# Chunked gated cross-attention with group norm, then a mixture-of-experts layer

A Trainium2 kernel in raw Bass, and a series of changes to it. Each change is traced through the code, then its result is given.

The kernel handles eight batches of 256 tokens in a software pipeline: while batch `b - 1` passes through the router and experts, later batches go through scores, states and normalisation. The tensor engine writes eight PSUM banks, most of which serve several purposes in turn. The scalar and vector engines split fp32 results into a high and a low fp16 part for three-product matmuls, Pool prepares masks, weighted values and roots, and SP moves most of the data. The gates are processed in two halves of four batches, by `gate_tokens`, `softplus`, `gate_rows`, `factors`, `turn_factors` and `token_factors`. Each engine runs its own instruction stream, and counting semaphores with explicit `wait_ge` values order every hand-over between engines.

## The inputs

The reference program's inputs, by name, type and shape:

~~~text
x: float32 [8, 256, 128]
ctx_1024: float32 [8, 256, 128]
L0_xattn_Wi_w: float32 [8, 384]
L0_xattn_Wi_b: float32 [8]
L0_xattn_Wf_w: float32 [8, 384]
L0_xattn_Wf_b: float32 [8]
L0_xattn_gn_w: float32 [128]
L0_xattn_gn_b: float32 [128]
L0_ffn_router_w: float32 [128, 8]
L0_ffn_w1: float32 [8, 128, 128]
L0_ffn_w2: float32 [8, 128, 128]
L0_ffn_shared_gate_up: float32 [128, 256]
L0_ffn_shared_down: float32 [128, 128]
L0_ffn_shared_gate_w: float32 [128, 1]
~~~

## The kernel

This version passes the check below. Parts that the changes do not touch are left out, as marked.

~~~python
import numpy as np
from contextlib import ExitStack
import concourse.bass as bass
from concourse import mybir
B, S, D = 8, 256, 128
H, HD = 8, 16
E = 8
P = 128
C = 64
NT = B * S // P
TPB = S // P
NC = S // C
VW = HD + 1
HW = H * VW
BH = B * H
GRP = 4
NG = NT // GRP
HB = B // 2
HR = HB * H
EPS = 1e-5
NEG = -1e30
K_ID, K_BLK, K_TRI, K_IOTA, K_ONE, K_EPS, K_HALF = 0, 128, 136, 200, 208, 209, 210
K_MASK = K_HALF + 16
K_COLS = K_MASK + H * VW
def xattn_moe(nc, x_d, ctx_d, wi_d, wf_d, bi_d, bf_d, gnw_d, gnb_d, router_d, gate_d, w1_d, w2_d, gu_d,
              down_d, const_d, sel_d, m_scratch, out_d):
    f32, f16, u32 = mybir.dt.float32, mybir.dt.float16, mybir.dt.uint32
    ALU, ACT, AX = mybir.AluOpType, mybir.ActivationFunctionType, mybir.AxisListType
    ctx = ExitStack()
    with ctx:
        def sb(name, shape, dt=f32):
            return ctx.enter_context(nc.sbuf_tensor(name, shape, dt))
        def sem(name):
            return ctx.enter_context(nc.semaphore(name))
# ... lines 35 to 76 left out
        T_G, T_EM, T_WQ, T_WK = 0, 2, 4, 6
# ... lines 78 to 125 left out
        bank = [ctx.enter_context(nc.psum_tensor(f"bank{i}", [P, 512], f32)) for i in range(8)]
# ... lines 127 to 139 left out
            "qT_done", "kT_done", "qT_hi", "kT_hi", "qT_lo", "kT_lo"))
        qT_copied = sem("qT_copied")
        v_hi, v_lo = sem("v_hi"), sem("v_lo")
        wgT_done, wg_split = sem("wgT_done"), sem("wg_split")
        gates_done, gtok_ready, gateT_done = sem("gates_done"), sem("gtok_ready"), sem("gateT_done")
        abs_ready, ln_ready, act_chain = sem("abs_ready"), sem("ln_ready"), sem("act_chain")
        m_ready, negR_ready, md_ready, fac_ready = sem("m_ready"), sem("negR_ready"), sem("md_ready"), \
            sem("fac_ready")
        tokT_done, tok_ready = sem("tokT_done"), sem("tok_ready")
        w1_in, w1_hi, w1_lo = sem("w1_in"), sem("w1_hi"), sem("w1_lo")
        dve_chain, pool_chain = sem("dve_chain"), sem("pool_chain")
        expo0_ready = sem("expo0_ready")
        kw_ready, expo_ready, decay_ready, xg_ready = sem("kw_ready"), sem("expo_ready"), \
            sem("decay_ready"), sem("xg_ready")
        scores_done, ct_ready, ct_hi, ct_lo = sem("scores_done"), sem("ct_ready"), sem("ct_hi"), sem("ct_lo")
        state_done, cst_ready, intra_done, inter_done, y_ready = sem("state_done"), sem("cst_ready"), \
            sem("intra_done"), sem("inter_done"), sem("y_ready")
        last_ready = sem("last_ready")
        vc_ready, back_copied, cT_hi = sem("vc_ready"), sem("back_copied"), sem("cT_hi")
        yw_ready, sq_ready, ve_ready, rstd_ready = sem("yw_ready"), sem("sq_ready"), sem("ve_ready"), \
            sem("rstd_ready")
        x2_ready, ve2_ready, rs2_ready, xn_ready = sem("x2_ready"), sem("ve2_ready"), sem("rs2_ready"), \
            sem("xn_ready")
        xnT_done, xnT_hi, xnT_lo = sem("xnT_done"), sem("xnT_hi"), sem("xnT_lo")
        logits_done, lg_ready, lm_ready, ex_ready, comb_ready = sem("logits_done"), sem("lg_ready"), \
            sem("lm_ready"), sem("ex_ready"), sem("comb_ready")
        combT_done, cT_ready = sem("combT_done"), sem("cT_ready")
        hid_done, cb_done, silu_ready, hc_ready, down_done = sem("hid_done"), sem("cb_done"), \
            sem("silu_ready"), sem("hc_ready"), sem("down_done")
        yT_ready, back_done, ob_ready = sem("yT_ready"), sem("back_done"), \
            sem("ob_ready")
        x_v = x_d.rearrange("b (t p) d -> p (b t) d", p=P)
        c_v = ctx_d.rearrange("b (t p) d -> p (b t) d", p=P)
        o_v = out_d.rearrange("b (t p) d -> p (b t) d", p=P)
        HSESS = E // 2 + 1
        block = ctx.enter_context(nc.Block())
        def store(sp, b):
            if b < B - 1:
                sp.wait_ge(ob_ready, b + 1)
            else:
                sp.wait_ge(last_ready, 1)
            sp.dma_start(o_v[:, b * TPB:(b + 1) * TPB, :], ob[:, b % 2]).then_inc(out_done[b % 2], 16)
        def normalise(dve, g):
            dve.wait_ge(rstd1_ready, g + 1)
            for t in range(g * GRP, (g + 1) * GRP):
                ins = nc.vector.tensor_scalar(q[:, t], xs[:, t], mv1[:, t, 0:1], rs1[:, t:t + 1],
                                              ALU.subtract, ALU.mult)
            ins.then_inc(q_ready, 1)
        def m_copy(eng, hf):
            r = slice(hf * HR, (hf + 1) * HR)
# ... lines 190 to 211 left out
        QBANK = (bank[0], bank[1], bank[5], bank[5])
        CBANK = (bank[2], bank[3], bank[2], bank[6])
        @block.sync
        def _(sp):
# ... lines 216 to 230 left out
            def q_planes(b):
                g = b * TPB // GRP
                sp.wait_ge(zeros_set, 2)
                sp.wait_ge(qT_hi, g + 1)
                sp.wait_ge(qT_lo, g + 1)
                if b >= 2:
                    sp.wait_ge(scores_done, TPB * (b - 1))
                for h in range(H):
                    r = slice(h * HD, (h + 1) * HD)
                    sp.dma_start(qblk[r, b % 2, :, h, :], qT2[r, :, b * S:(b + 1) * S])\
                        .then_inc(q_in[b % 2], 16)
            q_planes(0)
            q_planes(1)
            sp.dma_start(w1[:, 0:E, :], w1_d.rearrange("e d f -> d e f")).then_inc(w1_in, 16)
            sp.dma_start(w1[:, E:E + 2, :], gu_d.rearrange("d (g f) -> d g f", g=2)).then_inc(w1_in, 16)
            sp.dma_start(w2[:, 0:E, :], w2_d.rearrange("e f d -> f e d")).then_inc(ffn_in, 16)
            sp.dma_start(w2[:, E, :], down_d).then_inc(ffn_in, 16)
            sp.dma_start(wr[:, 0:E], router_d).then_inc(ffn_in, 16)
            sp.dma_start(wr[:, E:E + 1], gate_d).then_inc(ffn_in, 16)
            sp.dma_start(sel[:, :, :], sel_d).then_inc(ffn_in, 16)
            for b in range(B):
                if b == 1:
                    m_copy(sp, 1)
                if b + 2 < B:
# ... lines 255 to 262 left out
            for k in range(2):
                sp.wait_ge(out_done[k], 16 * (B // 2))
        @block.gpsimd
        def _(pool):
            G = nc.gpsimd
# ... lines 268 to 273 left out
            G.memset(qblk[:, 1].rearrange("p a h s -> p (a h s)").bitcast(f32), 0.0).then_inc(zeros_set, 1)
            pool.wait_ge(consts_in, 16)
            def inverse_root(g):
                pool.wait_ge(var1_ready, g + 1)
                s = slice(g * GRP, (g + 1) * GRP)
                G.tensor_tensor(rs1[:, s], ve1[:, s], neghalf[:, 0:GRP], ALU.pow).then_inc(rstd1_ready, 1)
            def values_low(g):
                pool.wait_ge(v_hi, g + 1)
                a = slice(g * GRP, (g + 1) * GRP)
                G.tensor_tensor(v2[:, 1, a, :, 0:HD], vc[:, a].rearrange("p t (h d) -> p t h d", h=H),
                                v2[:, 0, a, :, 0:HD], ALU.subtract).then_inc(v_lo, 1)
            def masked_g(b):
                if b >= 2:
                    pool.wait_ge(ct_ready, TPB * (b - 1))
                if b == HB:
                    pool.wait_ge(tok_ready, 2)
                for t in range(TPB if b >= 1 else 1):
                    ins = mask_tile(G, b, t)
                ins.then_inc(pool_chain, 1)
            def exponent(b):
                k = b % 2
                pool.wait_ge(pool_chain, b + 1)
                pool.wait_ge(m_in[k], 32 * (b // 2 + 1))
                minus_m(G, k, slice(0, TPB if b >= 1 else 1)).then_inc(expo_ready, 1)
            def weighted_values(b):
                k = b % 2
                pool.wait_ge(vc_ready, b * TPB // GRP + 1)
                if b >= 2:
                    pool.wait_ge(state_done, b - 1)
                for v in range(4):
                    a = b * TPB + (1 if v == 3 else 0)
                    G.tensor_tensor(
                        kw[:, k, v, :, 0:HD], vc[:, a].rearrange("p (h d) -> p h d", h=H),
                        tok[:, T_WK + v, b, :].rearrange("p (h o) -> p h o", o=1).to_broadcast([P, H, HD]),
                        ALU.mult)
                G.tensor_copy(kw[:, k, :, :, HD], tok[:, T_WK:T_WK + 4, b, :]).then_inc(kw_ready, 1)
            def residual_bias(b):
                if b >= 2:
                    pool.wait_ge(x2_ready, b - 1)
                for t in range(TPB):
                    ins = G.tensor_tensor(xg[:, b % 2, t], xs[:, b * TPB + t], gnb[:, :], ALU.add)
                ins.then_inc(xg_ready, 1)
            def times_weight(b):
                pool.wait_ge(y_ready, b + 1)
                if b >= 1:
                    pool.wait_ge(x2_ready, b)
                G.tensor_tensor(yw[:, :, :].rearrange("p t (h d) -> p t h d", h=H), y[:, :, :, 0:HD],
                                gnw[:, :].rearrange("p (o h d) -> p o h d", o=1, h=H)
                                .to_broadcast([P, TPB, H, HD]), ALU.mult).then_inc(yw_ready, 1)
            def head_root(b):
                pool.wait_ge(ve_ready, b + 1)
                G.tensor_tensor(rstd[:, :], ve[:, :], neghalf, ALU.pow).then_inc(rstd_ready, 1)
            def token_root(b):
                pool.wait_ge(ve2_ready, b + 1)
                G.tensor_tensor(rs2[:, :], ve2[:, :], neghalf[:, 0:TPB], ALU.pow).then_inc(rs2_ready, 1)
            def finish(b):
                pool.wait_ge(back_copied, b + 1)
                G.tensor_tensor(ob[:, b % 2], ob[:, b % 2], x2[:, b % 2], ALU.add).then_inc(ob_ready, 1)
            inverse_root(0)
            inverse_root(1)
            inverse_root(2)
            pool.wait_ge(gn_in, 32)
            residual_bias(0)
            pool.wait_ge(tok_ready, 1)
            masked_g(0)
            weighted_values(0)
            exponent(0)
            inverse_root(3)
            masked_g(1)
            values_low(0)
            exponent(1)
            weighted_values(1)
            pool.wait_ge(w1_hi, 1)
            G.tensor_tensor(w12[:, 1], w1[:, :, :], w12[:, 0], ALU.subtract).then_inc(w1_lo, 1)
            times_weight(0)
            head_root(0)
            residual_bias(1)
            token_root(0)
            masked_g(2)
            exponent(2)
            values_low(1)
            weighted_values(2)
            for b in range(1, B):
                if b + 2 < B:
                    masked_g(b + 2)
                    exponent(b + 2)
                times_weight(b)
                if b + 1 < B:
                    residual_bias(b + 1)
                head_root(b)
                if b >= 2:
                    finish(b - 2)
                if b + 2 < B:
                    weighted_values(b + 2)
                token_root(b)
                if b % 2 == 0 and b // 2 + 1 < NG:
                    values_low(b // 2 + 1)
            finish(B - 2)
        @block.scalar
        def _(act):
            A = nc.scalar
            A.preload_act_table_set("natural_log_exp_and_others")
            def values_high(g):
                act.wait_ge(vc_ready, g + 1)
                a = slice(g * GRP, (g + 1) * GRP)
                A.copy(v2[:, 0, a, :, 0:HD], vc[:, a].rearrange("p t (h d) -> p t h d", h=H)).then_inc(v_hi, 1)
            def ctx_high(g):
                s = slice(g * GRP * P, (g + 1) * GRP * P)
                act.wait_ge(kT_done, g + 1)
                A.copy(kT2[:, 0, s], CBANK[g][:, :]).then_inc(kT_hi, 1)
            def q_high(g):
                s = slice(g * GRP * P, (g + 1) * GRP * P)
                act.wait_ge(qT_done, g + 1)
                A.copy(qT2[:, 0, s], QBANK[g][:, :]).then_inc(qT_hi, 1)
            def q_copy(g):
                s = slice(g * GRP * P, (g + 1) * GRP * P)
                act.wait_ge(qT_lo, g + 1)
                A.copy(qT[:, s], QBANK[g][:, :]).then_inc(qT_copied, 1)
            def softplus(hf):
                r = slice(hf * HR, (hf + 1) * HR)
                act.wait_ge(gatew_in, 64)
                act.wait_ge(gateT_done, hf + 1)
                A.activation(absf[r, :], bank[6][r, S:2 * S], ACT.Abs, bias=bf[r, :]).then_inc(abs_ready, 1)
                act.wait_ge(abs_ready, hf + 1)
                A.activation(ef[r, :], absf[r, :], ACT.Exp, scale=-1.0).then_inc(act_chain, 1)
                act.wait_ge(act_chain, hf + 1)
                A.activation(lf[r, :], ef[r, :], ACT.Ln, bias=one[r, :]).then_inc(ln_ready, 1)
            def factors(hf):
                r = slice(hf * HR, (hf + 1) * HR)
                act.wait_ge(negR_ready, hf + 1)
                for n in range(NC - 1):
                    A.activation(wk[r, n, 0:(n + 1) * C], gg[r, 0:(n + 1) * C], ACT.Exp,
                                 bias=negR[r, n:n + 1])
                    A.activation(wq[r, (n + 1) * C:(n + 2) * C], mm[r, (n + 1) * C:(n + 2) * C],
                                 ACT.Exp, bias=mm[r, (n + 1) * C - 1:(n + 1) * C], scale=-1.0)
                act.wait_ge(md_ready, hf + 1)
                A.activation(em[r, :], md[r, :], ACT.Exp, scale=-1.0).then_inc(fac_ready, 1)
            def decay(b):
                act.wait_ge(expo_ready, b + 1)
                if b == 0:
                    act.wait_ge(expo0_ready, 1)
                f = dd[:, b % 2].rearrange("p t h i -> p (t h i)")
                A.activation(f, f, ACT.Exp).then_inc(decay_ready, 1)
            def ct_high(b):
                k = b % 2
                act.wait_ge(ct_ready, TPB * (b + 1))
                if b >= 2:
                    act.wait_ge(intra_done, TPB * (b - 1))
                A.copy(ct2[:, k, 0].rearrange("p t h i -> p (t h i)"),
                       ct[:, k].rearrange("p t h i -> p (t h i)")).then_inc(ct_hi, 1)
            def xn_high(b):
                act.wait_ge(xnT_done, b + 1)
                A.copy(xnT2[:, 0], pX[:, 0:S]).then_inc(xnT_hi, 1)
            def router_exp(b):
                act.wait_ge(lm_ready, b + 1)
                A.activation(ex[:, :, :], lm[:, :, :], ACT.Exp).then_inc(ex_ready, 1)
            def silu(b, s):
                n = HSESS * b + s
                act.wait_ge(hid_done, n + 1)
                if n >= 2:
                    act.wait_ge(hc_ready, n - 1)
                w = 2 * S if s < HSESS - 1 else S
                A.activation(hh[:, n % 2].rearrange("p e s -> p (e s)")[:, 0:w], pH[n % 2][:, 0:w],
                             ACT.Silu).then_inc(silu_ready, 1)
# ... lines 438 to 446 left out
            factors(0)
            act.wait_ge(m_out, 16)
            m_rows(act, 0)
            m_rows(act, 1)
            q_high(2)
            ctx_high(3)
            decay(0)
            act.wait_ge(ones_set, 6)
            values_high(0)
            q_copy(2)
            ct_high(0)
            act.wait_ge(w1_in, 32)
            A.copy(w12[:, 0], w1[:, :, :]).then_inc(w1_hi, 1)
            decay(1)
            q_high(3)
            def cT_high(b):
                act.wait_ge(combT_done, b + 1)
                A.copy(cT2[0:E + 1, :], pX[0:E + 1, S:2 * S]).then_inc(cT_hi, 1)
            def experts_sum(b):
                act.wait_ge(down_done, HSESS * (b + 1))
                A.copy(yT[:, :], pY[:, 0:S]).then_inc(yT_ready, 1)
            def back_copy(b):
                act.wait_ge(back_done, b + 1)
                if b >= 2:
                    act.wait_ge(out_done[b % 2], 16 * (b // 2))
                A.copy(ob[:, b % 2].rearrange("p t d -> p (t d)"), pY[:, 0:S]).then_inc(back_copied, 1)
            def square(b):
                act.wait_ge(y_ready, b + 1)
                A.activation(sq[:, :, :], y[:, :, :, 0:HD].rearrange("p t h d -> p (t h) d"), ACT.Square)\
                    .then_inc(sq_ready, 1)
            square(0)
            ct_high(1)
            q_copy(3)
            values_high(1)
            softplus(1)
            xn_high(0)
            factors(1)
            decay(2)
            for b in range(1, B + 1):
                f = b - 1
                if f >= 1:
                    experts_sum(f - 1)
                if b < B:
                    square(b)
                router_exp(f)
                A.preload_act_table_set("silu_and_others")
# ... lines 493 to 498 left out
                    ct_high(b + 1)
                silu(f, 2)
                if b % 2 == 0 and b // 2 + 1 < NG:
                    values_high(b // 2 + 1)
                silu(f, 3)
                silu(f, 4)
                if b < B:
                    A.preload_act_table_set("natural_log_exp_and_others")
                    xn_high(b)
                if b + 2 < B:
                    decay(b + 2)
            experts_sum(B - 1)
        @block.tensor
        def _(pe):
            PAIR = ((0, 0), (1, 0), (0, 1))
            pe.wait_ge(consts_in, 16)
            def turn_ctx(g):
                pe.wait_ge(ctx_in[g], 16)
                for t in range(GRP):
                    ins = pe.transpose(CBANK[g][:, t * P:(t + 1) * P], cx[:, g * GRP + t], ident)
                ins.then_inc(kT_done, 1)
            def turn_q(g):
                pe.wait_ge(q_ready, g + 1)
                for t in range(GRP):
                    ins = pe.transpose(QBANK[g][:, t * P:(t + 1) * P], q[:, g * GRP + t, :], ident)
                ins.then_inc(qT_done, 1)
            def gates(g):
                pe.wait_ge(qT_lo, g + 1)
                pe.wait_ge(kT_lo, g + 1)
                for t in range(g * GRP, (g + 1) * GRP):
                    o = bank[4][:, t * 16:(t + 1) * 16]
                    s = slice(t * P, (t + 1) * P)
                    for j, src in enumerate((qT2, kT2)):
                        for i, (u, v) in enumerate(PAIR):
                            ins = pe.matmul(o, src[:, u, s], wg2[:, v, j],
                                            start=(i + j == 0), stop=(i == 2 and j == 1))
                return ins
            def keep_busy(n):
                for i in range(n):
                    pe.matmul(bank[2][:, :], kT2[:, 0, 0:P], kT2[:, 0, 0:512], start=True, stop=True)
            def turn_gates(hf):
                n = hf + 1
                pe.wait_ge(gtok_ready, n)
                for i in range(2):
                    for t in range(TPB):
                        ins = pe.transpose(bank[6][0:n * HR, (i * TPB + t) * P:(i * TPB + t + 1) * P],
                                           gtok[:, i, t, 0:n * HB].rearrange("p b h -> p (b h)"), ident)
                ins.then_inc(gateT_done, 1)
            def turn_factors(hf):
                r = slice(hf * HR, (hf + 1) * HR)
                pe.wait_ge(fac_ready, hf + 1)
                pe.wait_ge(md_ready, hf + 1)
                if hf:
                    pe.wait_ge(tok_ready, hf)
                parts = [gg[r, 0:P], gg[r, P:S], em[r, 0:P], em[r, P:S], wq[r, 0:P], wq[r, P:S],
                         wk[r, 0, 0:P], wk[r, 1, 0:P], wk[r, 2, 0:P], wk[r, 2, P:S]]
                for i, part in enumerate(parts):
                    ins = pe.transpose(bank[7][:, i * HR:(i + 1) * HR], part, ident[r, r])
                ins.then_inc(tokT_done, 1)
            def scores(b, t):
                k = b % 2
                pe.wait_ge(q_in[k], 16 * H * (b // 2 + 1))
                if b == 0:
                    pe.wait_ge(qT_copied, t + 1)
                if b >= 1:
                    pe.wait_ge(ct_ready, TPB * (b - 1) + t + 1)
                for i, (u, v) in enumerate(PAIR):
                    for half in range(2):
                        n = 2 * t + half
                        a = b * S + n * C
                        ins = pe.matmul(pS[t][half * C:(half + 1) * C, :], kT2[:, u, a:a + C],
                                        qblk[:, k, v, :, n * C:(n + 1) * C],
                                        start=(i == 0), stop=(i == 2))
                ins.then_inc(scores_done, 1)
            def states(b):
                k = b % 2
                pe.wait_ge(kw_ready, b + 1)
                if b >= 1:
                    pe.wait_ge(y_ready, b)
                pe.matmul(pC[:, 0:3 * HW], cx[:, b * TPB], kw[:, k, 0:3].rearrange("p n h v -> p (n h v)"),
                          start=True, stop=False)
                pe.matmul(pC[:, 2 * HW:3 * HW], cx[:, b * TPB + 1], kw[:, k, 3].rearrange("p h v -> p (h v)"),
                          start=False, stop=True).then_inc(state_done, 1)
            def intra(b, t, hs):
                k = b % 2
                if t == 0 and hs[0] == 0:
                    pe.wait_ge(ct_lo, b + 1)
                    pe.wait_ge(v_lo, b * TPB // GRP + 1)
                    if b >= 1:
                        pe.wait_ge(y_ready, b)
                for h in hs:
                    for i, (u, v) in enumerate(PAIR):
                        for half in range(2):
                            r = slice(half * C, (half + 1) * C)
                            ins = pe.matmul(pP[r, t * HW + h * VW:t * HW + (h + 1) * VW],
                                            ct2[r, k, u, t, h, :], v2[r, v, b * TPB + t, h, :],
                                            start=(i == 0), stop=(i == 2))
                if hs[-1] == H - 1:
                    ins.then_inc(intra_done, 1)
            LOW, HIGH = range(H // 2), range(H // 2, H)
            def inter(b):
                k = b % 2
                pe.wait_ge(cst_ready, b + 1)
                for n in range(1, NC):
                    t, half = n // 2, n % 2
                    a = b * S + n * C
                    ins = pe.matmul(pC[half * C:(half + 1) * C, t * HW:(t + 1) * HW], qT[:, a:a + C],
                                    cst[:, k, n - 1].rearrange("p h v -> p (h v)"), start=True, stop=True)
                ins.then_inc(inter_done, 1)
            def xn_turn(b):
                pe.wait_ge(xn_ready, b + 1)
                pe.wait_ge(ct_ready, TPB * min(b + 2, B))
                for t in range(TPB):
                    ins = pe.transpose(pX[:, t * P:(t + 1) * P], xn[:, t], ident)
                ins.then_inc(xnT_done, 1)
            def logits(b):
                pe.wait_ge(xnT_lo, b + 1)
                for t in range(TPB):
                    s = slice(t * P, (t + 1) * P)
                    for i, (u, v) in enumerate(PAIR):
                        ins = pe.matmul(pX[:, S + t * (E + 1):S + (t + 1) * (E + 1)], xnT2[:, u, s], wr2[:, v],
                                        start=(i == 0), stop=(i == 2))
                ins.then_inc(logits_done, 1)
            def comb_turn(b):
# ... lines 623 to 625 left out
                ins.then_inc(combT_done, 1)
            def hidden(b, s):
                n = HSESS * b + s
                if n >= 2:
                    pe.wait_ge(silu_ready, n - 1)
                    if (n - 2) % HSESS == HSESS - 1:
                        pe.wait_ge(hc_ready, n - 1)
                for j in range(2):
                    for i, (u, v) in enumerate(PAIR):
                        ins = pe.matmul(pH[n % 2][:, j * S:(j + 1) * S], w12[:, u, 2 * s + j], xnT2[:, v],
                                        start=(i == 0), stop=(i == 2))
                ins.then_inc(hid_done, 1)
            def weights(b, s):
                n = HSESS * b + s
                if s == 0:
                    pe.wait_ge(cT_ready, b + 1)
                if n >= 1:
                    pe.wait_ge(hc_ready, n)
                for j in range(2 if s < HSESS - 1 else 1):
                    ins = pe.matmul(pB[:, j * S:(j + 1) * S], sel[:, 2 * s + j], cT2[:, :],
                                    start=True, stop=True)
                ins.then_inc(cb_done, 1)
            def down(b, s):
                n = HSESS * b + s
                pe.wait_ge(hc_ready, n + 1)
                if s == 0 and b >= 1:
                    pe.wait_ge(back_copied, b)
                for j in range(2 if s < HSESS - 1 else 1):
                    e = 2 * s + j
                    ins = pe.matmul(pY[:, 0:S], w2[:, e], hc[:, n % 2, j], start=(e == 0), stop=(e == E))
                ins.then_inc(down_done, 1)
            def back(b):
                pe.wait_ge(yT_ready, b + 1)
                for t in range(TPB):
                    ins = pe.transpose(pY[:, t * P:(t + 1) * P], yT[:, t * P:(t + 1) * P], ident)
                ins.then_inc(back_done, 1)
            turn_ctx(0)
            turn_q(0)
# ... lines 664 to 672 left out
            pe.wait_ge(wg_split, 1)
            gates(0)
            gates(1).then_inc(gates_done, 1)
            turn_gates(0)
            scores(0, 0)
            scores(0, 1)
            turn_factors(0)
            turn_q(2)
            turn_ctx(3)
            keep_busy(16)
            states(0)
            scores(1, 0)
            scores(1, 1)
            inter(0)
            intra(0, 0, range(H))
            intra(0, 1, range(H))
            pe.wait_ge(qT_copied, 3)
            turn_q(3)
            states(1)
            keep_busy(4)
            gates(2)
            gates(3).then_inc(gates_done, 1)
            turn_gates(1)
            inter(1)
            intra(1, 0, range(H))
            xn_turn(0)
            intra(1, 1, range(H))
            logits(0)
            pe.wait_ge(w1_lo, 1)
            pe.wait_ge(qT_copied, NG)
            for b in range(1, B + 1):
                f = b - 1
                ahead = b + 1 < B
                hidden(f, 0)
                if b == 1:
                    pe.wait_ge(md_ready, 2)
                hidden(f, 1)
                if b == 1:
                    turn_factors(1)
                if f >= 1:
                    back(f - 1)
                if ahead:
                    scores(b + 1, 0)
                comb_turn(f)
                if ahead:
                    states(b + 1)
                hidden(f, 2)
                if b == 1:
                    pe.wait_ge(tok_ready, 2)
                weights(f, 0)
                if ahead:
                    scores(b + 1, 1)
                weights(f, 1)
                down(f, 0)
                hidden(f, 3)
                weights(f, 2)
                down(f, 1)
                hidden(f, 4)
                if ahead:
                    inter(b + 1)
                weights(f, 3)
                down(f, 2)
                if ahead:
                    intra(b + 1, 0, LOW)
                if b < B:
                    xn_turn(b)
                if ahead:
                    intra(b + 1, 0, HIGH)
                weights(f, 4)
                down(f, 3)
                if ahead:
                    intra(b + 1, 1, LOW)
                down(f, 4)
                if ahead:
# ... lines 747 to 751 left out
        def _(dve):
            V = nc.vector
# ... lines 754 to 758 left out
            def settle(n=None):
                dve.wait_ge(dve_chain, chain[0] if n is None else n)
            def link(ins):
                step(ins)
                settle()
# ... lines 764 to 771 left out
            def moments(g, n):
# ... lines 773 to 776 left out
                s = slice(g * GRP, (g + 1) * GRP)
                V.tensor_scalar(ve1[:, s], mv1[:, s, 1], EPS, None, ALU.add).then_inc(var1_ready, 1)
            def ctx_low(g):
                s = slice(g * GRP * P, (g + 1) * GRP * P)
                dve.wait_ge(kT_hi, g + 1)
                V.tensor_tensor(kT2[:, 1, s], CBANK[g][:, :], kT2[:, 0, s], ALU.subtract).then_inc(kT_lo, 1)
            def q_low(g):
                s = slice(g * GRP * P, (g + 1) * GRP * P)
                dve.wait_ge(qT_hi, g + 1)
                V.tensor_tensor(qT2[:, 1, s], QBANK[g][:, :], qT2[:, 0, s], ALU.subtract)\
                    .then_inc(qT_lo, 1)
            def gate_tokens(hf):
                dve.wait_ge(gates_done, hf + 1)
                src = bank[4][:, 0:2 * H * NT].rearrange("p (b t g h) -> p b t g h", b=B, t=TPB, g=2)
                bs = slice(hf * HB, (hf + 1) * HB)
                for i in range(2):
                    for t in range(TPB):
                        ins = V.tensor_copy(gtok[:, i, t, bs], src[:, bs, t, i, :])
                ins.then_inc(gtok_ready, 1)
            def gate_rows(hf):
                r = slice(hf * HR, (hf + 1) * HR)
                gi, gf = bank[6][r, 0:S], bank[6][r, S:2 * S]
                dve.wait_ge(abs_ready, hf + 1)
                dve.wait_ge(gatew_in, 64)
                link(V.tensor_scalar(mf[r, :], gf, bf[r, :], 0.0, ALU.add, ALU.min))
                dve.wait_ge(ln_ready, hf + 1)
                link(V.tensor_tensor_scan(csum[r, :], mf[r, :], lf[r, :], 0.0, ALU.add, ALU.subtract))
                link(V.scalar_tensor_tensor(gg[r, :], gi, bi[r, :], csum[r, :], ALU.add, ALU.subtract))
                V.tensor_tensor_scan(mm[r, :], gg[r, :], gg[r, :], -3e38, ALU.max, ALU.max)\
                    .then_inc(m_ready, 1)
                dve.wait_ge(m_ready, hf + 1)
                V.tensor_scalar(negR[r, :], mm[r, C - 1::C], -1.0, None, ALU.mult).then_inc(negR_ready, 1)
                V.tensor_tensor(md[r, :], csum[r, :], mm[r, :], ALU.add).then_inc(md_ready, 1)
            def token_factors(hf):
                dve.wait_ge(tokT_done, hf + 1)
                V.tensor_copy(tok[:, :, hf * HB:(hf + 1) * HB].rearrange("p i b h -> p i (b h)"),
                              bank[7][:, 0:10 * HR].rearrange("p (i r) -> p i r", i=10)).then_inc(tok_ready, 1)
                dve.wait_ge(tok_ready, hf + 1)
            def centre(g):
                dve.wait_ge(ctx_in[g], 16)
# ... lines 817 to 819 left out
                V.scalar_tensor_tensor(vc[:, a].rearrange("p t (h d) -> p (t h) d", h=H), over(vsum[:, hs], HD),
                                       -1.0 / HD, x, ALU.mult, ALU.add).then_inc(vc_ready, 1)
            V.memset(qblk[:, 0].rearrange("p a h s -> p (a h s)").bitcast(f32), 0.0).then_inc(zeros_set, 1)
            moments(0, stats(0))
# ... lines 824 to 851 left out
            def scores_decay(b, t):
                k = b % 2
                dve.wait_ge(decay_ready, b + 1)
                dve.wait_ge(scores_done, TPB * b + t + 1)
                V.scalar_tensor_tensor(ct[:, k, t].rearrange("p h i -> p (h i)"), pS[t][:, :],
                                       HD ** -0.5, dd[:, k, t].rearrange("p h i -> p (h i)"),
                                       ALU.mult, ALU.mult).then_inc(ct_ready, 1)
            def states(b):
                dve.wait_ge(state_done, b + 1)
                if b >= 2:
                    dve.wait_ge(inter_done, b - 1)
                V.tensor_tensor(cst[:, b % 2].rearrange("p n h v -> p n (h v)"),
                                pC[:, 0:3 * HW].rearrange("p (n m) -> p n m", n=3),
                                mask.rearrange("p (o m) -> p o m", o=1).to_broadcast([P, 3, HW]),
                                ALU.mult).then_inc(cst_ready, 1)
# ... lines 867 to 875 left out
            def variance(b):
                dve.wait_ge(sq_ready, b + 1)
                link(V.tensor_reduce(vs[:, :], sq[:, :, :], AX.X, ALU.add))
                V.scalar_tensor_tensor(ve[:, :], vs[:, :], 1.0 / HD, den2[:, :, :].rearrange("p t h -> p (t h)"),
                                       ALU.mult, ALU.add).then_inc(ve_ready, 1)
            def group_norm(b):
                k = b % 2
                dve.wait_ge(rstd_ready, b + 1)
                dve.wait_ge(yw_ready, b + 1)
                dve.wait_ge(xg_ready, b + 1)
                if b >= 2:
                    dve.wait_ge(ob_ready, b - 1)
                link(V.tensor_tensor(yn[:, :, :].rearrange("p t (h d) -> p (t h) d", h=H),
                                     yw[:, :, :].rearrange("p t (h d) -> p (t h) d", h=H),
                                     over(rstd[:, :], HD), ALU.mult))
                V.tensor_tensor(x2[:, k], yn[:, :, :], xg[:, k], ALU.add).then_inc(x2_ready, 1)
                dve.wait_ge(x2_ready, b + 1)
                for t in range(TPB):
                    step(V.bn_stats(st2[:, t], x2[:, k, t]))
                settle()
                for t in range(TPB):
                    step(V.bn_aggr(mv2[:, t], st2[:, t]))
                settle()
                V.tensor_scalar(ve2[:, :], mv2[:, :, 1], EPS, None, ALU.add).then_inc(ve2_ready, 1)
            def layer_norm(b):
                dve.wait_ge(rs2_ready, b + 1)
                if b >= 1:
                    dve.wait_ge(xnT_done, b)
                for t in range(TPB):
                    ins = V.tensor_scalar(xn[:, t], x2[:, b % 2, t], mv2[:, t, 0:1], rs2[:, t:t + 1],
                                          ALU.subtract, ALU.mult)
                ins.then_inc(xn_ready, 1)
            def xn_low(b):
                dve.wait_ge(xnT_hi, b + 1)
                V.tensor_tensor(xnT2[:, 1], pX[:, 0:S], xnT2[:, 0], ALU.subtract).then_inc(xnT_lo, 1)
            def den_low(b):
                dve.wait_ge(y_ready, b + 1)
# ... lines 913 to 961 left out
            def cT_low(b):
                dve.wait_ge(cT_hi, b + 1)
                V.tensor_tensor(cT2[32:32 + E + 1, :], pX[0:E + 1, S:2 * S], cT2[0:E + 1, :], ALU.subtract)\
                    .then_inc(cT_ready, 1)
            def weigh(b, s):
                n = HSESS * b + s
                dve.wait_ge(silu_ready, n + 1)
                dve.wait_ge(cb_done, n + 1)
                if n >= 2:
                    dve.wait_ge(down_done, n - 1)
                if s < HSESS - 1:
                    V.tensor_tensor(hc[:, n % 2].rearrange("p e s -> p (e s)"), pB[:, :],
                                    hh[:, n % 2].rearrange("p e s -> p (e s)"), ALU.mult)\
                        .then_inc(hc_ready, 1)
                else:
                    link(V.tensor_tensor(up[:, :], pH[n % 2][:, S:2 * S], hh[:, n % 2, 0], ALU.mult))
                    V.tensor_tensor(hc[:, n % 2, 0], pB[:, 0:S], up[:, :], ALU.mult).then_inc(hc_ready, 1)
            def low_half(b):
                dve.wait_ge(ct_hi, b + 1)
                if b >= 2:
                    dve.wait_ge(intra_done, TPB * (b - 1))
                ct_low(V, b % 2).then_inc(ct_lo, 1)
# ... lines 984 to 988 left out
            ctx_low(3)
            centre(1)
            sums(0)
            den_square(den_guard(den_high(den_low(0))))
            variance(0)
            for t in range(TPB):
                scores_decay(1, t)
            q_low(3)
            states(1)
            gate_tokens(1)
            low_half(1)
            group_norm(0)
            layer_norm(0)
            gate_rows(1)
            dve.wait_ge(ffn_in, 16 * 5)
            link(V.tensor_copy(wr2[:, 0], wr[:, :]))
            link(V.tensor_tensor(wr2[:, 1], wr[:, :], wr2[:, 0], ALU.subtract))
            xn_low(0)
            for b in range(1, B + 1):
                f = b - 1
                ahead = b + 1 < B
                if b < B:
                    sums(b)
                route(f, b)
                if b < B:
                    variance(b)
                cT_low(f)
                if b == 1:
                    token_factors(1)
                if ahead:
                    scores_decay(b + 1, 0)
                weigh(f, 0)
                if ahead:
                    scores_decay(b + 1, 1)
                    states(b + 1)
                weigh(f, 1)
                if b < B:
# ... lines 1026 to 1028 left out
                    low_half(b + 1)
                if b < B:
                    layer_norm(b)
                weigh(f, 3)
                if b % 2 == 1 and b // 2 + 2 < NG:
                    centre(b // 2 + 2)
                if b < B:
                    xn_low(b)
                weigh(f, 4)
            k = (B - 1) % 2
            dve.wait_ge(back_done, B)
            dve.wait_ge(out_done[k], 16 * ((B - 1) // 2))
            V.tensor_tensor(ob[:, k], pY[:, 0:S].rearrange("p (t d) -> p t d", t=TPB), x2[:, k], ALU.add)\
                .then_inc(last_ready, 1)
def constants():
    c = np.zeros((P, K_COLS), np.float32)
    p = np.arange(P)
    c[:, K_ID:K_ID + P] = np.eye(P)
    c[p, K_BLK + p // HD] = 1
    c[:, K_TRI:K_TRI + C] = np.where(np.arange(C)[None, :] < (p % C)[:, None], NEG, 0)
    c[:, K_IOTA:K_IOTA + E] = np.arange(E)
    c[:, K_ONE] = 1
    c[:, K_EPS] = EPS
    c[:, K_HALF:K_HALF + 16] = -0.5
    for h in range(H):
        c[h * HD:(h + 1) * HD, K_MASK + h * VW:K_MASK + (h + 1) * VW] = HD ** -0.5
    sel = np.zeros((64, E + 1, P), np.float16)
    for e in range(E + 1):
        sel[e, e] = 1
        sel[32 + e, e] = 1
    return c, sel
def kernel(**inputs):
# ... lines 1061 to 1067 left out
    named = [("x", a["x"]), ("ctx", a["ctx_1024"]), ("wi", a["L0_xattn_Wi_w"]), ("wf", a["L0_xattn_Wf_w"]),
             ("bi", _np.tile(a["L0_xattn_Wi_b"], B).reshape(BH, 1)),
             ("bf", _np.tile(a["L0_xattn_Wf_b"], B).reshape(BH, 1)),
             ("gnw", _np.tile(a["L0_xattn_gn_w"], (P, 1))), ("gnb", _np.tile(a["L0_xattn_gn_b"], (P, 1))),
# ... lines 1072 to 1075 left out
    for name, v in named:
        arrays[f"in_{name}"] = v
        args.append(nc.dram_tensor(f"in_{name}", v.shape, _mybir.dt.from_np(v.dtype),
                                   kind="ExternalInput").ap())
    args.append(nc.dram_tensor("m_scratch", (NC, BH, C), _mybir.dt.float32, kind="Internal").ap())
    args.append(nc.dram_tensor("out_0", (B, S, D), _mybir.dt.float32, kind="ExternalOutput").ap())
# ... lines 1082 to 1085 left out
~~~

## The check

Each version is built for the chip and then run in the instruction-level simulator with its race detector on. The run must end, and the outputs must be finite and agree with the reference within bounds. A version can fail by a data race (a PSUM bank conflict among them), a semaphore race, a deadlock, NaN or inf, wrong values, a read of memory that it has not written, or a refusal by the build. The simulator fills memory that was never written with NaN and refuses most reads of bytes that still belong to an earlier tile.

## Change 1, to the kernel above

~~~diff
--- before.py
+++ after.py
@@ -174,10 +174,7 @@
         HSESS = E // 2 + 1
         block = ctx.enter_context(nc.Block())
         def store(sp, b):
-            if b < B - 1:
-                sp.wait_ge(ob_ready, b + 1)
-            else:
-                sp.wait_ge(last_ready, 1)
+            sp.wait_ge(ob_ready, b + 1)
             sp.dma_start(o_v[:, b * TPB:(b + 1) * TPB, :], ob[:, b % 2]).then_inc(out_done[b % 2], 16)
         def normalise(dve, g):
             dve.wait_ge(rstd1_ready, g + 1)
@@ -241,8 +238,8 @@
                         .then_inc(q_in[b % 2], 16)
             q_planes(0)
             q_planes(1)
-            sp.dma_start(w1[:, 0:E, :], w1_d.rearrange("e d f -> d e f")).then_inc(w1_in, 16)
-            sp.dma_start(w1[:, E:E + 2, :], gu_d.rearrange("d (g f) -> d g f", g=2)).then_inc(w1_in, 16)
+            sp.dma_start(w1[:, 0:E, :], w1_d.rearrange("e d f -> d e f")).then_inc(ffn_in, 16)
+            sp.dma_start(w1[:, E:E + 2, :], gu_d.rearrange("d (g f) -> d g f", g=2)).then_inc(ffn_in, 16)
             sp.dma_start(w2[:, 0:E, :], w2_d.rearrange("e f d -> f e d")).then_inc(ffn_in, 16)
             sp.dma_start(w2[:, E, :], down_d).then_inc(ffn_in, 16)
             sp.dma_start(wr[:, 0:E], router_d).then_inc(ffn_in, 16)
@@ -343,11 +340,11 @@
             values_low(0)
             exponent(1)
             weighted_values(1)
-            pool.wait_ge(w1_hi, 1)
-            G.tensor_tensor(w12[:, 1], w1[:, :, :], w12[:, 0], ALU.subtract).then_inc(w1_lo, 1)
             times_weight(0)
             head_root(0)
             residual_bias(1)
+            pool.wait_ge(w1_hi, 1)
+            G.tensor_tensor(w12[:, 1], w1[:, :, :], w12[:, 0], ALU.subtract).then_inc(w1_lo, 1)
             token_root(0)
             masked_g(2)
             exponent(2)
@@ -368,7 +365,8 @@
                 token_root(b)
                 if b % 2 == 0 and b // 2 + 1 < NG:
                     values_low(b // 2 + 1)
-            finish(B - 2)
+            for b in range(B - 2, B):
+                finish(b)
         @block.scalar
         def _(act):
             A = nc.scalar
@@ -455,8 +453,6 @@
             values_high(0)
             q_copy(2)
             ct_high(0)
-            act.wait_ge(w1_in, 32)
-            A.copy(w12[:, 0], w1[:, :, :]).then_inc(w1_hi, 1)
             decay(1)
             q_high(3)
             def cT_high(b):
@@ -477,10 +473,12 @@
             square(0)
             ct_high(1)
             q_copy(3)
+            act.wait_ge(ffn_in, 16 * 7)
+            A.copy(w12[:, 0], w1[:, :, :]).then_inc(w1_hi, 1)
             values_high(1)
             softplus(1)
+            factors(1)
             xn_high(0)
-            factors(1)
             decay(2)
             for b in range(1, B + 1):
                 f = b - 1
@@ -508,6 +506,7 @@
                 if b + 2 < B:
                     decay(b + 2)
             experts_sum(B - 1)
+            back_copy(B - 1)
         @block.tensor
         def _(pe):
             PAIR = ((0, 0), (1, 0), (0, 1))
@@ -533,9 +532,6 @@
                             ins = pe.matmul(o, src[:, u, s], wg2[:, v, j],
                                             start=(i + j == 0), stop=(i == 2 and j == 1))
                 return ins
-            def keep_busy(n):
-                for i in range(n):
-                    pe.matmul(bank[2][:, :], kT2[:, 0, 0:P], kT2[:, 0, 0:512], start=True, stop=True)
             def turn_gates(hf):
                 n = hf + 1
                 pe.wait_ge(gtok_ready, n)
@@ -679,7 +675,6 @@
             turn_factors(0)
             turn_q(2)
             turn_ctx(3)
-            keep_busy(16)
             states(0)
             scores(1, 0)
             scores(1, 1)
@@ -689,7 +684,6 @@
             pe.wait_ge(qT_copied, 3)
             turn_q(3)
             states(1)
-            keep_busy(4)
             gates(2)
             gates(3).then_inc(gates_done, 1)
             turn_gates(1)
@@ -697,6 +691,7 @@
             intra(1, 0, range(H))
             xn_turn(0)
             intra(1, 1, range(H))
+            turn_factors(1)
             logits(0)
             pe.wait_ge(w1_lo, 1)
             pe.wait_ge(qT_copied, NG)
@@ -704,11 +699,7 @@
                 f = b - 1
                 ahead = b + 1 < B
                 hidden(f, 0)
-                if b == 1:
-                    pe.wait_ge(md_ready, 2)
                 hidden(f, 1)
-                if b == 1:
-                    turn_factors(1)
                 if f >= 1:
                     back(f - 1)
                 if ahead:
@@ -727,13 +718,13 @@
                 hidden(f, 3)
                 weights(f, 2)
                 down(f, 1)
-                hidden(f, 4)
                 if ahead:
                     inter(b + 1)
                 weights(f, 3)
                 down(f, 2)
                 if ahead:
                     intra(b + 1, 0, LOW)
+                hidden(f, 4)
                 if b < B:
                     xn_turn(b)
                 if ahead:
@@ -995,12 +986,12 @@
                 scores_decay(1, t)
             q_low(3)
             states(1)
+            low_half(1)
             gate_tokens(1)
-            low_half(1)
             group_norm(0)
+            gate_rows(1)
             layer_norm(0)
-            gate_rows(1)
-            dve.wait_ge(ffn_in, 16 * 5)
+            dve.wait_ge(ffn_in, 16 * 7)
             link(V.tensor_copy(wr2[:, 0], wr[:, :]))
             link(V.tensor_tensor(wr2[:, 1], wr[:, :], wr2[:, 0], ALU.subtract))
             xn_low(0)
@@ -1035,11 +1026,6 @@
                 if b < B:
                     xn_low(b)
                 weigh(f, 4)
-            k = (B - 1) % 2
-            dve.wait_ge(back_done, B)
-            dve.wait_ge(out_done[k], 16 * ((B - 1) // 2))
-            V.tensor_tensor(ob[:, k], pY[:, 0:S].rearrange("p (t d) -> p t d", t=TPB), x2[:, k], ALU.add)\
-                .then_inc(last_ready, 1)
 def constants():
     c = np.zeros((P, K_COLS), np.float32)
     p = np.arange(P)
~~~

The change removes `keep_busy`, loads `w1` under `ffn_in`, moves the `w12` split, `gate_rows(1)`, `factors(1)`, `turn_factors(1)` and `hidden(f, 4)`, and sends the last batch through `back_copy` and `finish`. Two things are to be checked: whether the waits among `gate_rows(1)`, `factors(1)`, `turn_factors(1)` and `xn_high(0)` form no cycle, and whether `hidden(0, 1)` starts only after `md_ready` reaches 2.

`gate_rows(1)` waits for `abs_ready` and `ln_ready` at 2 from `softplus(1)`, which needs `gateT_done` 2 from `turn_gates(1)`, ahead of `xn_turn(0)` on the tensor queue. `factors(1)` needs `negR_ready` and `md_ready` at 2 from `gate_rows(1)`. `layer_norm(0)` comes next on the vector queue; its `rs2_ready` needs Pool to pass `w1_hi`, raised before `softplus(1)` once seven DMAs bring `ffn_in` to 112. Then `xn_turn(0)` runs and `turn_factors(1)` takes `fac_ready` 2. `xn_high(0)`, behind `factors(1)`, feeds `xn_low(0)` and `logits(0)`. Every dependency points forward, so there is no cycle.

`turn_factors(1)` executes `pe.wait_ge(md_ready, hf + 1)` with `hf` = 1 and precedes `logits(0)`. `hidden(0, 1)` is later in that stream, so it starts only after `md_ready` is 2, behind the linked `bank[6]` reads in `gate_rows(1)`.

Pool's loop calls `finish(0)` to `finish(5)` and the tail adds two, giving `store` its `ob_ready` 8. `back_copy(7)` needs `out_done[1]` at 48, supplied by stores 1, 3 and 5.

Verdict: it passes the check.

Result: the version passed the check.

## Change 2, to the kernel above

~~~diff
--- before.py
+++ after.py
@@ -480,7 +480,6 @@
             values_high(1)
             softplus(1)
             xn_high(0)
-            factors(1)
             decay(2)
             for b in range(1, B + 1):
                 f = b - 1
@@ -505,6 +504,8 @@
                 if b < B:
                     A.preload_act_table_set("natural_log_exp_and_others")
                     xn_high(b)
+                if b == 1:
+                    factors(1)
                 if b + 2 < B:
                     decay(b + 2)
             experts_sum(B - 1)
@@ -549,7 +550,7 @@
                 pe.wait_ge(fac_ready, hf + 1)
                 pe.wait_ge(md_ready, hf + 1)
                 if hf:
-                    pe.wait_ge(tok_ready, hf)
+                    pe.wait_ge(hc_ready, HSESS)
                 parts = [gg[r, 0:P], gg[r, P:S], em[r, 0:P], em[r, P:S], wq[r, 0:P], wq[r, P:S],
                          wk[r, 0, 0:P], wk[r, 1, 0:P], wk[r, 2, 0:P], wk[r, 2, P:S]]
                 for i, part in enumerate(parts):
@@ -679,7 +680,7 @@
             turn_factors(0)
             turn_q(2)
             turn_ctx(3)
-            keep_busy(16)
+            keep_busy(12)
             states(0)
             scores(1, 0)
             scores(1, 1)
@@ -689,7 +690,6 @@
             pe.wait_ge(qT_copied, 3)
             turn_q(3)
             states(1)
-            keep_busy(4)
             gates(2)
             gates(3).then_inc(gates_done, 1)
             turn_gates(1)
@@ -707,7 +707,7 @@
                 if b == 1:
                     pe.wait_ge(md_ready, 2)
                 hidden(f, 1)
-                if b == 1:
+                if b == 2:
                     turn_factors(1)
                 if f >= 1:
                     back(f - 1)
@@ -717,7 +717,7 @@
                 if ahead:
                     states(b + 1)
                 hidden(f, 2)
-                if b == 1:
+                if b == 2:
                     pe.wait_ge(tok_ready, 2)
                 weights(f, 0)
                 if ahead:
@@ -727,13 +727,13 @@
                 hidden(f, 3)
                 weights(f, 2)
                 down(f, 1)
-                hidden(f, 4)
                 if ahead:
                     inter(b + 1)
                 weights(f, 3)
                 down(f, 2)
                 if ahead:
                     intra(b + 1, 0, LOW)
+                hidden(f, 4)
                 if b < B:
                     xn_turn(b)
                 if ahead:
@@ -995,9 +995,9 @@
                 scores_decay(1, t)
             q_low(3)
             states(1)
-            gate_tokens(1)
             low_half(1)
             group_norm(0)
+            gate_tokens(1)
             layer_norm(0)
             gate_rows(1)
             dve.wait_ge(ffn_in, 16 * 5)
@@ -1013,7 +1013,7 @@
                 if b < B:
                     variance(b)
                 cT_low(f)
-                if b == 1:
+                if b == 2:
                     token_factors(1)
                 if ahead:
                     scores_decay(b + 1, 0)
~~~

The change moves `factors(1)`, `turn_factors(1)` and `token_factors(1)` later, gates the second transpose on `hc_ready`, shortens the `keep_busy` runs, and shifts `hidden(f, 4)` and `gate_tokens(1)`. Two things are to be checked: whether `bank[7]` is free of unread data when `turn_factors(1)` and the `weights` calls write it, and whether `tok_ready` can reach 2 while `masked_g(HB)` holds up the later Pool work.

`token_factors(0)` reads `bank[7]` and raises `tok_ready` to 1. Pool waits for that before `weighted_values(0)`, whose `kw_ready` the tensor queue awaits in `states(0)`, so every `weights(0, s)` comes after the read. `turn_factors(1)` waits for `hc_ready` at `HSESS` = 5, raised by `weigh(0, 4)`, the last reader of batch 0's `weights` results. `weights(1, 0)` stands behind `pe.wait_ge(tok_ready, 2)`, raised when `token_factors(1)` has read the bank. Each write has the preceding read behind it.

Pool meets `masked_g(4)` in iteration 2, with `kw_ready` and `expo_ready` at 4 and `rstd_ready`, `yw_ready` and `rs2_ready` at 2. `turn_factors(1)` needs `hc_ready` 5, `md_ready` 2 from `gate_rows(1)`, and `fac_ready` 2 from `factors(1)` in the scalar queue's iteration 1. Before `token_factors(1)`, `variance(2)` takes `sq_ready` 3 from `square(2)`, and `cT_low(1)` takes `cT_hi` 2 from `cT_high(1)`. `scores(3, 0)` takes `ct_ready` 5 from `scores_decay(2, 0)`. The Pool counts already delivered suffice, so `tok_ready` reaches 2 and releases `masked_g(4)`.

Verdict: it passes the check.

Result: the version passed the check.

## Change 3, on top of change 1

~~~diff
--- before.py
+++ after.py
@@ -146,7 +146,7 @@
         m_ready, negR_ready, md_ready, fac_ready = sem("m_ready"), sem("negR_ready"), sem("md_ready"), \
             sem("fac_ready")
         tokT_done, tok_ready = sem("tokT_done"), sem("tok_ready")
-        w1_in, w1_hi, w1_lo = sem("w1_in"), sem("w1_hi"), sem("w1_lo")
+        w1_hi, w1_lo = sem("w1_hi"), sem("w1_lo")
         dve_chain, pool_chain = sem("dve_chain"), sem("pool_chain")
         expo0_ready = sem("expo0_ready")
         kw_ready, expo_ready, decay_ready, xg_ready = sem("kw_ready"), sem("expo_ready"), \
@@ -154,7 +154,6 @@
         scores_done, ct_ready, ct_hi, ct_lo = sem("scores_done"), sem("ct_ready"), sem("ct_hi"), sem("ct_lo")
         state_done, cst_ready, intra_done, inter_done, y_ready = sem("state_done"), sem("cst_ready"), \
             sem("intra_done"), sem("inter_done"), sem("y_ready")
-        last_ready = sem("last_ready")
         vc_ready, back_copied, cT_hi = sem("vc_ready"), sem("back_copied"), sem("cT_hi")
         yw_ready, sq_ready, ve_ready, rstd_ready = sem("yw_ready"), sem("sq_ready"), sem("ve_ready"), \
             sem("rstd_ready")
@@ -699,7 +698,11 @@
                 f = b - 1
                 ahead = b + 1 < B
                 hidden(f, 0)
+                if b == 1:
+                    pe.wait_ge(md_ready, 2)
                 hidden(f, 1)
+                if b == 1:
+                    turn_factors(1)
                 if f >= 1:
                     back(f - 1)
                 if ahead:
@@ -718,6 +721,7 @@
                 hidden(f, 3)
                 weights(f, 2)
                 down(f, 1)
+                hidden(f, 4)
                 if ahead:
                     inter(b + 1)
                 weights(f, 3)
~~~

The change drops the declarations of `w1_in` and `last_ready`, and adds to the tensor loop a `md_ready` wait, a `turn_factors(1)` call and a `hidden(f, 4)` call before `inter(b + 1)`. Two things are to be checked: whether `hid_done` rises once per session that `silu` counts, and whether every write of `bank[7]` by `turn_factors(1)` is ordered against the read in `token_factors(1)`.

`hidden(0, 4)` now appears twice in one iteration: after `down(f, 1)` and again after `intra(b + 1, 0, LOW)`. Both calls have n = 4, write `pH[0]` and wait for `silu_ready` 3, which `silu(0, 2)` meets. The first raises `hid_done` to 5, so `silu(0, 4)`, needing that and `hc_ready` 3, reads `pH[0][:, 0:256]`. Between the calls the tensor queue waits for `cst_ready` 3, `hc_ready` 3, `ct_lo` 3, `v_lo` 2 and `y_ready` 2; `silu(0, 4)` raises `silu_ready` to 5. The second call can therefore write `pH[0]` during the read. The Trainium skill's PSUM page calls that a bank collision which hardware does not arbitrate.

A second fault follows: six increments per batch let `silu(1, 0)` pass `hid_done` 6 before `hidden(1, 0)`. It stands behind `silu(0, 4)`, so the collision comes first.

For `bank[7]`, `token_factors(1)` follows `cT_low(0)`, which needs `cT_hi` 1 and hence `combT_done` 1 from `comb_turn(0)`, behind both `turn_factors(1)` calls. Matmuls complete in program order, so that read is ordered; the write of `pH[0]` is not.

Verdict: it fails with a data race.

Result: the version failed with a data race.

~~~text
PsumBankConflict: PSUM bank conflict (core 0): PE WRITE(bank5) and the earlier Activation READ(bank5) both use PSUM bank 5, partitions 0-31, and nothing orders them: the earlier instruction is Activation instruction #56 and engine PE is only synchronized with Activation instructions through #54. Two engines may not access one 2048-byte PSUM bank within the same 32-partition quadrant at the same time, reads included and whether or not their bytes overlap (here partitions 0-127 on Activation and 0-127 on PE): the bank is one single-ported RAM per partition and the hardware does not arbitrate. On trn2 the NEFF runs to completion and NRT reports TRAINIUM_NC_ERROR_TYPE_PSUM_COLLISION (NRT_EXEC_COMPLETED_WITH_ERR, code 1004), a colliding read can return corrupted data and a colliding Activation or DVE write is mostly dropped; measured for every pairing of a PE write, an Activation read or write and a DVE read or write in one block, clean across quadrants and across banks. Order the two with a semaphore wait, or put them on different banks. (neuron-cc's scheduler fences such pairs, in a pass concourse does not run; Tile serializes the accesses to each PSUM bank.)
[cut]
~~~

## Change 4, on top of change 2

~~~diff
--- before.py
+++ after.py
@@ -174,10 +174,7 @@
         HSESS = E // 2 + 1
         block = ctx.enter_context(nc.Block())
         def store(sp, b):
-            if b < B - 1:
-                sp.wait_ge(ob_ready, b + 1)
-            else:
-                sp.wait_ge(last_ready, 1)
+            sp.wait_ge(ob_ready, b + 1)
             sp.dma_start(o_v[:, b * TPB:(b + 1) * TPB, :], ob[:, b % 2]).then_inc(out_done[b % 2], 16)
         def normalise(dve, g):
             dve.wait_ge(rstd1_ready, g + 1)
@@ -727,13 +724,13 @@
                 hidden(f, 3)
                 weights(f, 2)
                 down(f, 1)
+                hidden(f, 4)
                 if ahead:
                     inter(b + 1)
                 weights(f, 3)
                 down(f, 2)
                 if ahead:
                     intra(b + 1, 0, LOW)
-                hidden(f, 4)
                 if b < B:
                     xn_turn(b)
                 if ahead:
@@ -1039,7 +1036,7 @@
             dve.wait_ge(back_done, B)
             dve.wait_ge(out_done[k], 16 * ((B - 1) // 2))
             V.tensor_tensor(ob[:, k], pY[:, 0:S].rearrange("p (t d) -> p t d", t=TPB), x2[:, k], ALU.add)\
-                .then_inc(last_ready, 1)
+                .then_inc(ob_ready, 1)
 def constants():
     c = np.zeros((P, K_COLS), np.float32)
     p = np.arange(P)
~~~

The change makes every `store` wait on `ob_ready`, has the final vector add increment `ob_ready` instead of `last_ready`, and returns `hidden(f, 4)` to its place before `inter(b + 1)`. Two things are to be checked: whether `ob_ready` reaches `B - 1` only after `finish(B - 2)` has written `ob`, and whether `pH[n % 2]` has been fully read when `hidden(f, 4)` overwrites it.

`finish(0)` to `finish(6)` on Pool add seven to `ob_ready`. `store` for batch 6 waits for 7 and sends `ob[:, 0]`, which `finish(6)` updates in place. The final vector add, on `ob[:, 1]`, now raises the same semaphore. It waits for `back_done` 8 and for `out_done[1]` 48, from stores 1, 3 and 5; `group_norm(7)` earlier required `ob_ready` 6. `back_done` 8 lies behind `down(7, 0)`, which needs `back_copied` 7. That count releases `finish(6)` but does not show that it has ended.

With `ob_ready` at 6 and `finish(6)` not yet complete on Pool, the vector add can therefore make it 7. The batch 6 store then passes and can send `ob[:, 0]` without `x2[:, 0]` added; `finish(6)` arrives as the eighth increment. The wait for 7 cannot tell the two sources apart.

`hidden(f, 4)` has n = 5f + 4 and waits for `silu_ready` 5f + 3, raised by `silu(f, 2)`, the reader of session n - 2 in that `pH[n % 2]`. Only session 4 is also read there by `weigh`, so this place holds.

Verdict: it fails with a semaphore race.

Result: the version failed with a semaphore race.

~~~text
SemaphoreRace: DVE (I-3578) increments semaphore 195:ob_ready from 7 to 8 and is not ordered after SP (I-202)'s wait for it >= 7, which can be met by Pool (I-427) (incremented it to 7) and also by this update: on hardware the wait may pass after either.
~~~
